# A change to a kernel

A Trainium2 kernel in raw Bass. Each change is traced through the code before it is run; then its result is given, and at the end why.

## The inputs

From the reference program:

~~~python
kernel_name = 'mk_cond_resid_d2_seqx_r2_c152d2'
~~~

The reference program's inputs, by name, type and shape:

~~~text
x: float32 [4, 1024, 1024]
fside_BxSx1_0: float32 [4, 1024, 1]
cond_2048: float32 [4, 1024]
L1_cond_W_emb: float32 [1024, 2048]
L1_cond_b_emb: float32 [2048]
L1_cond_g_norm: float32 [1024]
L1_cond_W_qkv: float32 [1024, 3072]
L1_cond_g_q: float32 [64]
L1_cond_g_k: float32 [64]
L1_cond_W_out: float32 [1024, 1024]
~~~

## The kernel

This version passes the check below. Parts that the changes do not touch are left out, as marked.

~~~python
from contextlib import ExitStack
import concourse.bass as bass
from concourse import mybir
F32 = mybir.dt.float32
F32R = mybir.dt.float32r
BF16 = mybir.dt.bfloat16
I32 = mybir.dt.int32
U8 = mybir.dt.uint8
ALU = mybir.AluOpType
ACT = mybir.ActivationFunctionType
AX = mybir.AxisListType.X
P = 128
LOWEST = -3.4028234663852886e38
SIGN = -2147483648
def wait(e, sem, value):
    if not isinstance(value, int) or value > 0:
        e.wait_ge(sem, value)
def wait_apart(e, sem, value, passed):
    e.wait_ge(sem, value)
    if not isinstance(value, int):
        e.sem_inc(passed, 1)
def cond_block(nc, x, s_in, cond, w_emb, b_emb, g_norm, w_qkv, g_q, g_k, w_out, out, ctx):
    B, N, D = x.shape
    T = N // P
    KT = D // P
    DH = g_q.shape[0]
    HEADS = D // DH
    PAIRS = HEADS // 2
    TOPK = 10240
    STEPS = 32
    UNROLL = 8
    WARM = 12
    EPS = 1e-6
    HALF = N // 2
    CHUNK = T * N // 4
    NC = B * KT
    assert T == 8 and KT == 8 and PAIRS == 8 and HALF == 512 and DH == 64
    def sem(name):
        return ctx.enter_context(nc.semaphore(name))
    def sb(name, shape, dt=F32):
        return ctx.enter_context(nc.sbuf_tensor(name, shape, dt))
    keys = sb("keys", [P, T, N])
    wh = sb("wh", [P, KT, 3, P], F32R)
    pt = sb("pt", [P, 2, N])
    stage = sb("stage", [P, 4, P], F32R)
    sq = sb("sq", [P, 4, DH])
    qkn = sb("qkn", [P, 2, 4, DH])
    otok = sb("otok", [P, T, P])
    ostg = sb("ostg", [P, N])
    trash = sb("trash", [P, CHUNK], U8)
# ... lines 51 to 71 left out
    flip2 = sb("flip2", [P, 2], I32)
    thr_f = thr.bitcast(F32)
    inner = ExitStack()
    xn = inner.enter_context(nc.sbuf_tensor("xn", [P, 2, KT, N], F32R))
    wl = inner.enter_context(nc.sbuf_tensor("wl", [P, KT, 3, P], F32R))
    v2 = inner.enter_context(nc.sbuf_tensor("v2", [P, 2, T, 2, DH + 1], F32))
    heads_t = inner.enter_context(nc.sbuf_tensor("heads_t", [DH + 1, N], F32))
    sB0 = inner.enter_context(nc.sbuf_tensor("sB0", [P, 4, N], F32R))
    sA0 = inner.enter_context(nc.sbuf_tensor("sA0", [P, 4, N], F32R))
    sB1 = inner.enter_context(nc.sbuf_tensor("sB1", [P, 4, N], F32R))
    sA1 = inner.enter_context(nc.sbuf_tensor("sA1", [P, 4, N], F32R))
    inner.close()
    sA, sB = [sA0, sA1], [sB0, sB1]
    wemb_v = sb("wemb", [P, KT, 2 * N])
    wf = sb("wf", [P, KT, 3, P])
    oTt = sb("oTt", [P, 2, KT, P])
    sb("v2_rest", [P, 2 * T * 2 * (DH + 1) - 2 * N])
    xtmp = sb("xtmp", [P, 2, HALF])
    wo = sb("wo", [P, KT, N])
    xin = sb("xin", [P, 2, N])
    xr = sb("xr", [P, 4, N])
# ... lines 93 to 96 left out
    w_full, w_high, w_low = (a[:].rearrange("p k s c -> p (k s c)") for a in (wf, wh, wl))
    tb = eqm
    mask = xr[:].rearrange("p a n -> p (a n)").bitcast(BF16)
    ones = stage[:].rearrange("p a n -> p (a n)").bitcast(BF16)[:, 0:HALF]
    mask_cuts = [0, 3072, 5632, 7168, T * N]
    cond_rows = pt[0:B, :, :]
    xres, yout = pt[:, 0, :], pt[:, 1, :]
    pst = ctx.enter_context(nc.psum_tensor("pst", [P, 4, HALF], F32))
    ppv = ctx.enter_context(nc.psum_tensor("ppv", [P, 2, HALF], F32))
    pax = ctx.enter_context(nc.psum_tensor("pax", [P, 2, HALF], F32))
    paxr = pax[:].bitcast(F32R)
    d_par, d_wemb, d_gqk, d_s, d_tb, d_w, d_wo = (
        sem(n) for n in ("d_par", "d_wemb", "d_gqk", "d_s", "d_tb", "d_w", "d_wo"))
# ... lines 110 to 115 left out
        sem(n) for n in ("c_pool", "c_cst", "c_par", "c_parT", "c_cnd", "c_rows", "c_cndT"))
    k_max, k_key, k_exp, k_diag = sem("k_max"), sem("k_key"), sem("k_exp"), sem("k_diag")
    passed = sem("passed")
    y_mask, y_sum, y_up = sem("y_mask"), sem("y_sum"), sem("y_up")
    z_init, z_cnt, z_sum, z_tot, z_up = (sem(n) for n in ("z_init", "z_cnt", "z_sum", "z_tot", "z_up"))
    f_dve, f_tri, f_x1, f_sq, f_rs, f_xr, f_xt, f_ev = (
        sem(n) for n in ("f_dve", "f_tri", "f_x1", "f_sq", "f_rs", "f_xr", "f_xt", "f_ev"))
    a_qkv, a_sq, a_v, a_ss, a_rs, a_hi, a_lo, a_tr, a_ev, a_row, a_g, a_qk = (
        sem(n) for n in ("a_qkv", "a_sq", "a_v", "a_ss", "a_rs", "a_hi", "a_lo", "a_tr", "a_ev", "a_row", "a_g", "a_qk"))
    m_s, m_mx, m_cb, m_row, m_ev = (sem(n) for n in ("m_s", "m_mx", "m_cb", "m_row", "m_ev"))
    t_st, t_ex, t_pv, t_mv, t_tk, t_rl, t_on, t_ot, t_oe = (
        sem(n) for n in ("t_st", "t_ex", "t_pv", "t_mv", "t_tk", "t_rl", "t_on", "t_ot", "t_oe"))
    o_wi, o_mm, o_add = sem("o_wi"), sem("o_mm"), sem("o_add")
    d_ost = sem("d_ost")
    d_oin = [sem(f"d_oin{t}") for t in range(2)]
    w_h, w_l, f_lo, c_one = (sem(n) for n in ("w_h", "w_l", "f_lo", "c_one"))
    oT_scr = nc.dram_tensor("oT_scr", [D, N], F32, kind="Internal").ap()
    oT_pairs = oT_scr.rearrange("(i p) n -> p i n", p=P)
    x_v = x.rearrange("b (p t) n -> b p t n", t=T)
    out_v = out.rearrange("b (p t) n -> b p t n", t=T)
    wqkv_v = w_qkv.rearrange("(k p) (s i c) -> p k s i c", p=P, s=3, i=PAIRS)
    def qkv_bank(alone, t):
        return ppv[:, 0, :] if alone and t % 2 else pax[:, 0, :]
    def max_banks(alone, j):
        return ppv if alone and (j + j // T) % 2 else pax
    def heads_of(k, t):
        return ostg[:, t * P:(t + 1) * P] if k == KT - 1 else oTt[:, t % 2, k, :]
    CST = 2
    class Sync:
        def __init__(self, e):
            self.e = e
        def setup(self):
# ... lines 148 to 153 left out
            e.dma_start(gqk[:, 0, :], g_q.partition_broadcast(P)).then_inc(d_gqk, 16)
            e.dma_start(gqk[:, 1, :], g_k.partition_broadcast(P)).then_inc(d_gqk, 16)
            e.dma_start(wemb_v[:], w_emb.rearrange("(k p) n -> p k n", p=P)).then_inc(d_wemb, 16)
            self.load_w(0)
            e.sem_inc(d_ost, 16)
        def load_keys(self, b):
            e = self.e
            for t in range(T):
                e.dma_start(keys[:, t, :], x_v[b, :, t, :]).then_inc(d_key[t], 16)
                if t == 0:
                    e.dma_start(tb[:], cond[b, :].partition_broadcast(P)).then_inc(d_tb, 16)
        def load_w(self, i):
            for s in range(3):
                self.e.dma_start(wf[:, :, s, :], wqkv_v[:, :, s, i, :]).then_inc(d_w, 16)
        def search_alone(self, b):
            pass
        def x_tile(self, b, t):
            self.e.dma_start(xin[:, t % 2, :], x_v[b, :, t, :]).then_inc(d_xin[t % 2], 16)
# ... lines 172 to 202 left out
                            self.residual(ob, t + 1, c)
                    if t + 2 < T:
                        self.heads_tile(ob, t + 2)
        def heads_tile(self, b, t):
            e = self.e
            if t > 1:
                e.wait_ge(o_mm, 2 * T * b + 2 * (t - 1))
            e.dma_start(oTt[:, t % 2, 0:KT - 1, :],
                        oT_pairs[:, 0:KT - 1, t * P:(t + 1) * P]).then_inc(d_oin[t % 2], 16)
        def residual(self, b, t, c):
            self.e.dma_start(xres[:, c * HALF:(c + 1) * HALF],
                             out_v[b, :, t, c * HALF:(c + 1) * HALF]).then_inc(d_res[c], 16)
        def prep_alone(self, b, kb):
            e = self.e
            if kb is not None:
                e.wait_ge(f_xr, T * (b + 1))
                self.load_keys(kb)
            e.wait_ge(a_qkv, T * (PAIRS * b + 1))
            self.load_w(1)
        def pair(self, b, i, par, search, prep, first):
            e, gp = self.e, PAIRS * b + i
            if not first:
                for h in range(2):
                    e.wait_ge(t_oe, 2 * (gp - 1) + h + 1)
                    e.dma_start(oT_pairs[:, i - 1, h * HALF:(h + 1) * HALF],
                                ostg[:, h * HALF:(h + 1) * HALF]).then_inc(d_ost, 16)
            if prep:
                wait_apart(e, a_qkv, T * (gp + 2), passed)
                self.load_w((i + 2) % PAIRS)
            else:
                e.wait_ge(t_pv, CST + 2 * T * gp)
                e.dma_start(wo[:], w_out.rearrange("(k p) n -> p k n", p=P)).then_inc(d_wo, 16)
        def finish(self):
            for c in range(2):
                self.e.wait_ge(d_y[c], 16 * T * B)
                self.e.wait_ge(d_x1[c], 16 * T // 2 * B)
    class Pool:
        def __init__(self, e):
            self.e = e
        def setup(self):
# ... lines 243 to 255 left out
            e.wait_ge(a_g, 1)
            for t in range(T):
                self.keys_tile(0, t)
            self.split_w(0)
        def split_w(self, n):
            e = self.e
            for c in range(3):
                cols = slice(c * N, (c + 1) * N)
                e.wait_ge(w_h, 3 * n + c + 1)
                e.tensor_tensor(w_low[:, cols], w_full[:, cols], w_high[:, cols].bitcast(F32),
                                ALU.subtract).then_inc(w_l, 1)
        def keys_tile(self, b, t):
            e, k = self.e, T * b + t
            wait_apart(e, k_key, 3 * k + 3, passed)
            e.affine_select(out=keys[:, t, :], in_=keys[:, t, :], compare_op=ALU.not_equal, fill=LOWEST,
                            base=t, pattern=[[-1, N]], channel_multiplier=T).then_inc(k_diag, 1)
            wait_apart(e, k_diag, k + 1, passed)
        def search_alone(self, b):
            pass
        def boundary(self, ob, fb):
# ... lines 276 to 278 left out
            for t in range(T):
# ... lines 280 to 284 left out
                if t % 4 == 3:
                    for k in range(KT):
                        m = 2 * KT * fb + KT * (t // 4) + k
                        cols = slice(t // 4 * HALF, (t // 4 + 1) * HALF)
                        e.wait_ge(f_ev, m + 1)
                        e.tensor_tensor(xn[:, 1, k, cols], xtmp[:, k % 2, :], xn[:, 0, k, cols].bitcast(F32),
                                        ALU.subtract).then_inc(f_lo, 1)
        def prep_tile(self, gp, t):
            e, u = self.e, T * gp + t
            cols = slice(4 * (t % 2), 4 * (t % 2) + 4)
            st, qk = stage, qkn[:, t % 2]
            wait_apart(e, a_ss, u + 1, passed)
            e.tensor_scalar(rs[:, cols], ss[:, cols], 1.0 / DH, EPS, ALU.mult, ALU.add).then_inc(a_rs, 1)
            e.wait_ge(a_rs, 4 * u + 1)
            e.tensor_tensor(rs[:, cols], rs[:, cols], half4[:], ALU.pow).then_inc(a_rs, 1)
            wait_apart(e, a_qk, u + 1, passed)
            e.wait_ge(a_rs, 4 * u + 2)
            e.tensor_tensor(qk, qk, rs[:, cols].unsqueeze(2).broadcast_to([P, 4, DH]), ALU.mult).then_inc(a_rs, 1)
            e.wait_ge(a_rs, 4 * u + 3)
            e.tensor_tensor(qk[:, 0:2, :], qk[:, 0:2, :], gain_qk[:].unsqueeze(1).broadcast_to([P, 2, DH]),
                            ALU.mult).then_inc(a_rs, 1)
            if not isinstance(u, int) or u > 0:
                wait_apart(e, a_tr, u, passed)
            wait_apart(e, a_rs, 4 * u + 4, passed)
            e.tensor_copy(st[:, 0:2, 0:DH], qk[:, 0:2, :])
            e.tensor_copy(st[:, 2:4, DH:P], qk[:, 2:4, :]).then_inc(a_hi, 1)
        def prep_rows(self, gp, par, tiles):
            e = self.e
            wait_apart(e, a_qkv, T * gp + 1, passed)
            wait_apart(e, a_hi, tiles, passed)
            wait_apart(e, w_l, 3 * (gp + 1), passed)
            e.memset(sA[par][DH:DH + 1, 0:2, :].bitcast(F32), 0.0).then_inc(a_row, 1)
            e.memset(sA[par][DH:DH + 1, 2:4, :].bitcast(F32), -1.0).then_inc(a_row, 1)
            wait_apart(e, a_row, 2 * (gp + 1), passed)
        def prep_alone(self, b, kb):
            gp = PAIRS * b
            for t in range(T):
                self.prep_tile(gp, t)
                if t == 0:
                    e = self.e
                    wait_apart(e, a_qkv, T * gp + 1, passed)
                    e.memset(v2[:, :, :, :, DH:DH + 1], 1.0).then_inc(c_one, 1)
                    wait_apart(e, c_one, b + 1, passed)
                    self.prep_rows(gp, 0, T * gp + 1)
                if kb is not None and t > 0:
                    self.keys_tile(kb, t - 1)
            if kb is not None:
                self.keys_tile(kb, T - 1)
            self.split_w(gp + 1)
        def pair(self, b, i, par, search, prep, first):
            e, gp = self.e, PAIRS * b + i
            if prep:
                self.prep_rows(gp + 1, 1 - par, T * (gp + 1))
            else:
                wait_apart(e, d_wo, 16 * (b + 1), passed)
                for k in range(KT):
                    cols = slice(k * P, (k + 1) * P)
                    w = e.tensor_tensor(wo[:, k, cols], wo[:, k, cols], ident, ALU.add)
                w.then_inc(o_wi, 1)
            for t in range(T):
                if prep:
                    self.prep_tile(gp + 1, t)
            if prep:
                self.split_w(gp + 2)
        def finish(self):
            pass
    class Scalar:
        def __init__(self, e):
            self.e = e
        def setup(self):
# ... lines 355 to 358 left out
            e.activation(carry[:], half4[:, 0:1], ACT.Copy).then_inc(t_ex, CST)
            e.wait_ge(c_par, 1)
            e.activation(paramsT[:], pax[:, 0, 0:NC + 24], ACT.Copy).then_inc(c_parT, 1)
            for c in range(3):
                self.split_w(0, c)
        def split_w(self, n, c):
            e, cols = self.e, slice(c * N, (c + 1) * N)
            e.wait_ge(d_w, 48 * (n + 1))
            e.activation(w_high[:, cols], w_full[:, cols], ACT.Copy).then_inc(w_h, 1)
        def keys_tile(self, b, t):
            e, k = self.e, T * b + t
            e.wait_ge(k_max, 2 * k + 2)
            e.activation(keys[:, t, :], keys[:, t, :], ACT.Exp, bias=knm[:, t:t + 1],
                         accum_out=kz[:, t:t + 1]).then_inc(k_exp, 1)
        def search_alone(self, b):
            pass
        def boundary(self, ob, fb):
# ... lines 376 to 379 left out
            if fb is not None:
                for g in range(2):
# ... lines 382 to 395 left out
                    for k in range(KT):
                        m = 2 * KT * fb + KT * g + k
                        wait_apart(e, f_xt, m + 1, passed)
                        e.activation(xn[:, 0, k, g * HALF:(g + 1) * HALF], ppv[:, k % 2, :], ACT.Identity,
                                     scale=gain[:, k, bass.ds(fb, 1)], bias=gain[:, KT + k, bass.ds(fb, 1)])
                        if not isinstance(m, int) or m > 1:
                            wait_apart(e, f_lo, m - 1, passed)
                        e.activation(xtmp[:, k % 2, :], ppv[:, k % 2, :], ACT.Identity,
                                     scale=gain[:, k, bass.ds(fb, 1)],
                                     bias=gain[:, KT + k, bass.ds(fb, 1)]).then_inc(f_ev, 1)
            if ob is not None:
# ... lines 407 to 413 left out
        def prep_tile(self, gp, par, t, alone=False, z=None):
            e, u = self.e, T * gp + t
            bank = qkv_bank(alone, t)
            e.wait_ge(a_qkv, u + 1)
            if z is not None:
                self.search_tot(z)
            wait(e, a_ss, u)
            e.activation(sq[:].rearrange("p h d -> p (h d)"), bank[:, 0:4 * DH], ACT.Square).then_inc(a_sq, 1)
            wait(e, a_lo, u - 1)
            e.activation(qkn[:, t % 2].rearrange("p h d -> p (h d)"), bank[:, 0:4 * DH], ACT.Copy).then_inc(a_qk, 1)
            e.activation(v2[:, par, t, :, 0:DH], bank[:, 4 * DH:6 * DH].rearrange("p (h d) -> p h d", h=2),
                         ACT.Copy).then_inc(a_v, 1)
        def stack_tile(self, gp, par, t):
            e, u = self.e, T * gp + t
            e.wait_ge(a_tr, u + 1)
            src = pax[:, 1, :].rearrange("p (h c) -> p h c", h=4)
            cols = slice(t * P, (t + 1) * P)
            e.activation(sB[par][:, :, cols], src, ACT.Copy)
            e.activation(sA[par][0:DH, 2:4, cols], src[DH:P, 2:4, :], ACT.Copy)
            e.activation(sA[par][0:DH, 0:2, cols], src[0:DH, 0:2, :], ACT.Copy).then_inc(a_ev, 1)
        def max_row(self, gp, par, hh):
            e = self.e
            e.wait_ge(m_row, 2 * gp + hh + 1)
            e.activation(sA[par][DH:DH + 1, hh, :], pax[DH:DH + 1, :, :].rearrange("p a b -> p (a b)"),
                         ACT.Copy).then_inc(m_ev, 1)
        def exp(self, gp, hh, kt):
            e, w = self.e, T * (2 * gp + hh) + kt
            e.wait_ge(t_st, w + 1)
            e.wait_ge(t_pv, CST + w - 1)
            e.activation(pt[:, kt % 2, :], pst[:, 2 * (kt % 2):2 * (kt % 2) + 2, :].rearrange("p a b -> p (a b)"),
                         ACT.Exp, scale=DH ** -0.5).then_inc(t_ex, 1)
        def out_move(self, gp, hh):
            e, g = self.e, 2 * gp + hh
            e.wait_ge(t_pv, CST + T * (g + 1))
            e.activation(heads_t[:], ppv[0:DH + 1, :, :].rearrange("p a b -> p (a b)"), ACT.Copy).then_inc(t_mv, 1)
        def out_rows(self, gp, h, stored):
            e = self.e
            wait_apart(e, t_ot, 2 * gp + h + 1, passed)
            if stored is not None:
                e.wait_ge(d_ost, 32 * stored + 16)
            e.activation(ostg[:, h * HALF:(h + 1) * HALF], pax[:, 1, :], ACT.Copy).then_inc(t_oe, 1)
        def prep_alone(self, b, kb):
            gp = PAIRS * b
            for t in range(T):
                self.prep_tile(gp, 0, t, True)
                if kb is not None:
                    self.keys_tile(kb, t)
                if t > 1:
                    self.stack_tile(gp, 0, t - 2)
            self.stack_tile(gp, 0, T - 2)
            self.stack_tile(gp, 0, T - 1)
            for c in range(3):
                self.split_w(gp + 1, c)
            self.max_row(gp, 0, 0)
        def pair(self, b, i, par, search, prep, first):
            gp = PAIRS * b + i
            self.exp(gp, 0, 0)
            self.max_row(gp, par, 1)
            for t in range(T):
                if t < T - 1:
                    self.exp(gp, 0, t + 1)
                else:
                    self.exp(gp, 1, 0)
                    self.out_move(gp, 0)
                if t == 0 and not first:
                    self.out_rows(gp - 1, 0, (PAIRS - 1) * b + i - 1)
                if prep:
                    if t > 1:
                        self.stack_tile(gp + 1, 1 - par, t - 2)
                    self.prep_tile(gp + 1, 1 - par, t, z=step_before(b, i, t) if search else None)
                elif search and t in (0, 4):
                    self.search_tot(step_before(b, i, t // 2))
                if t == 0 and not first:
                    self.out_rows(gp - 1, 1, None)
            for t in range(T):
                if t < T - 1:
                    self.exp(gp, 1, t + 1)
                if search and not prep and t in (0, 4, 7):
                    self.search_tot(STEPS * b + 4 * i + {0: 1, 4: 2, 7: 3}[t])
                if prep and t < 2:
                    self.stack_tile(gp + 1, 1 - par, T - 2 + t)
                if prep and t == T // 2:
                    self.max_row(gp + 1, 1 - par, 0)
                if prep and t in (3, 5, 6):
                    self.split_w(gp + 2, (3, 5, 6).index(t))
            self.out_move(gp, 1)
        def finish(self):
            pass
    class Vector:
        def __init__(self, e):
            self.e = e
# ... lines 505 to 673 left out
        def row_max(self, gp, j, alone=False):
# ... lines 675 to 693 left out
        def prep_alone(self, b, kb):
            gp = PAIRS * b
            for t in range(T):
                if kb is not None:
                    self.keys_first(kb, t)
                self.prep_sums(gp, t)
                if t > 0:
                    self.prep_split(gp, t - 1)
                if kb is not None and t > 0:
                    self.keys_last(kb, t - 1)
            self.prep_split(gp, T - 1)
            if kb is not None:
                self.keys_last(kb, T - 1)
            for j in range(2 * T):
                self.row_max(gp, j, True)
        def pair(self, b, i, par, search, prep, first):
            gp = PAIRS * b + i
            if search and first:
                self.search_init(b + 1)
            z = STEPS * b + 4 * i
            for t in range(T):
                before = step_before(b, i, t) if search else None
                if prep:
                    self.prep_sums(gp + 1, t)
                    if t == T - 1:
                        self.normalise(gp, 0)
                    if t > 0:
                        self.prep_split(gp + 1, t - 1)
                    if before is not None:
                        self.search_update(before)
                    if search:
                        self.search_count(z + t // 2, 2 * (t % 2))
                    if t == T - 1:
                        self.prep_split(gp + 1, t)
                    if search:
                        self.search_count(z + t // 2, 2 * (t % 2) + 1)
                else:
                    if t == T // 2:
                        self.normalise(gp, 0)
                    if before is not None:
                        self.search_update(before)
                    if search:
                        self.search_count(z + t // 2, 2 * (t % 2))
                        self.search_count(z + t // 2, 2 * (t % 2) + 1)
            if search and not prep:
                self.search_update(z + 3)
            if prep:
                for j in range(2 * T):
                    self.row_max(gp + 1, j)
            self.normalise(gp, 1)
        def finish(self):
            pass
    class Tensor:
        def __init__(self, e):
            self.e = e
# ... lines 749 to 829 left out
            i.then_inc(o_mm, 1)
        def prep_tile(self, gp, t, alone=False, z=None):
            e, u = self.e, T * gp + t
            if t == 0:
                e.wait_ge(w_l, 3 * (gp + 1))
            elif t > 1 or not alone:
                e.wait_ge(a_v, u - 1 if alone else u)
            for k in range(KT):
                for m, (a, w) in enumerate(((0, wh), (0, wl), (1, wh))):
                    i = e.matmul(qkv_bank(alone, t)[:, 0:6 * DH], xn[:, a, k, t * P:(t + 1) * P],
                                 w[:, k, :, :].rearrange("p s c -> p (s c)"), start=(k == 0 and m == 0),
                                 stop=(k == KT - 1 and m == 2))
            i.then_inc(a_qkv, 1)
            if z is not None:
                self.search_sum(z)
        def search_sum(self, z):
            e = self.e
            e.wait_ge(z_cnt, CST + 4 * z + 4)
            e.matmul(pax[:, 0, 6 * DH:6 * DH + 4], allp[:], cnt[:, 0:4], start=True, stop=True).then_inc(z_sum, 1)
        def transpose_tile(self, gp, t):
            e, u = self.e, T * gp + t
            e.wait_ge(a_lo, u + 1)
            if t > 0:
                e.wait_ge(a_ev, u)
            for h in range(4):
                i = e.transpose(paxr[:, 1, h * P:(h + 1) * P], stage[:, h, :], identr[:])
            i.then_inc(a_tr, 1)
        def score_max(self, gp, par, j, alone=False):
# ... lines 858 to 871 left out
        def max_row(self, gp, hh):
            e = self.e
            e.wait_ge(m_cb, 2 * gp + hh + 1)
            for q in range(T):
                i = e.matmul(pax[0:DH + 1, q // 4, (q % 4) * P:(q % 4 + 1) * P], mz[:, hh, q:q + DH + 1],
                             identr[:], start=True, stop=True)
            i.then_inc(m_row, 1)
        def scores(self, gp, par, hh, kt):
            e, w = self.e, T * (2 * gp + hh) + kt
            if kt == 0:
                e.wait_ge(m_ev, 2 * gp + hh + 1)
            e.wait_ge(t_ex, CST + w - 1)
            for m, (op, k) in enumerate(((sA[par], DH + 1), (sB[par], P))):
                for c in range(2):
                    i = e.matmul(pst[:, 2 * (kt % 2) + c, :], op[0:k, 2 + hh, kt * P:(kt + 1) * P],
                                 op[0:k, hh, c * HALF:(c + 1) * HALF], start=(m == 0), stop=(m == 1),
                                 skip_group_check=True)
            i.then_inc(t_st, 1)
        def values(self, gp, par, hh, kt, between=None, first=None):
            e, w = self.e, T * (2 * gp + hh) + kt
            if kt == 0:
                if first is not None:
                    e.wait_ge(c_one, first)
                e.wait_ge(t_on, CST + 2 * gp + hh)
            e.wait_ge(t_ex, CST + w + 1)
            for c in range(2):
                i = e.matmul(ppv[0:DH + 1, c, :], v2[:, par, kt, hh, :], pt[:, kt % 2, c * HALF:(c + 1) * HALF],
                             start=(kt == 0), stop=(kt == T - 1))
                if c == 0 and between is not None:
                    between()
            i.then_inc(t_pv, 1)
        def out_tokens(self, gp, hh):
            e, g = self.e, 2 * gp + hh
# ... lines 905 to 919 left out
        def prep_alone(self, b, kb):
            e, gp = self.e, PAIRS * b
            wait(e, t_oe, 2 * gp)
            e.wait_ge(f_lo, 2 * KT * (b + 1))
            if isinstance(gp, int) and gp == 0:
                e.wait_ge(c_cndT, 2)
                e.wait_ge(d_gqk, 32)
            for t in range(T):
                self.prep_tile(gp, t, True)
                if t > 1:
                    self.transpose_tile(gp, t - 2)
            self.transpose_tile(gp, T - 2)
            self.transpose_tile(gp, T - 1)
            for j in range(2 * T):
                self.score_max(gp, 0, j, True)
                if j == T:
                    self.max_row(gp, 0)
        def pair(self, b, i, par, search, prep, first):
            e, gp = self.e, PAIRS * b + i
            self.scores(gp, par, 0, 0)
            if not first:
                self.out_tokens(gp - 1, 1)
            self.max_row(gp, 1)
            for t in range(T):
                if t < T - 1:
                    self.scores(gp, par, 0, t + 1)
                else:
                    self.scores(gp, par, 1, 0)
                self.values(gp, par, 0, t, first=b + 1 if first and t == 0 else None)
                if t == 0:
                    e.wait_ge(m_ev, 2 * gp + 2)
                    if not first:
                        self.out_rows(gp - 1, 0)
                if prep and t > 1:
                    if t == 2 and not first:
                        e.wait_ge(t_oe, 2 * gp)
                    self.transpose_tile(gp + 1, t - 2)
                if prep:
                    self.prep_tile(gp + 1, t, z=step_before(b, i, t) if search else None)
                elif search and t in (0, 4):
                    self.search_sum(step_before(b, i, t // 2))
                if t == 0 and not first:
                    self.out_rows(gp - 1, 1)
            gaps = ["row" if n == 9 else (n if n < 8 else n - 2 if n > 9 else None)
                    for n in range(3 * T - 6)] if prep else [None] * (3 * T - 6)
            def fill():
                what = gaps.pop(0)
                if what == "row":
                    self.max_row(gp + 1, 0)
                elif what is not None:
                    self.score_max(gp + 1, 1 - par, what)
            self.out_tokens(gp, 0)
            self.scores(gp, par, 1, 1)
            if prep:
                self.transpose_tile(gp + 1, T - 2)
            self.scores(gp, par, 1, 2)
            self.values(gp, par, 1, 0)
            if search and not prep:
                self.search_sum(STEPS * b + 4 * i + 1)
            if prep:
                self.transpose_tile(gp + 1, T - 1)
            self.values(gp, par, 1, 1)
            fill()
            for t in range(2, T):
                if t < T - 1:
                    self.scores(gp, par, 1, t + 1)
                    fill()
                self.values(gp, par, 1, t, fill)
                fill()
                if search and not prep and t in (4, 7):
                    self.search_sum(STEPS * b + 4 * i + {4: 2, 7: 3}[t])
        def finish(self):
            pass
    F_STEPS = 8 + 4 * T
    def step_before(b, i, t):
        if t % 2 or (isinstance(i, int) and i == 0 and t == 0):
            return None
        return STEPS * b + 4 * i + t // 2 - 1
# ... lines 998 to 1014 left out
        def _(e):
            program(Sync(e))
# ... lines 1017 to 1028 left out
NAMES = ["x", "fside_BxSx1_0", "cond_2048", "L1_cond_W_emb", "L1_cond_b_emb", "L1_cond_g_norm",
         "L1_cond_W_qkv", "L1_cond_g_q", "L1_cond_g_k", "L1_cond_W_out"]
def kernel(**inputs):
# ... lines 1032 to 1036 left out
    for name in NAMES:
        a = np.ascontiguousarray(inputs[name])
        arrays[f"in_{name}"] = a
        args.append(nc.dram_tensor(f"in_{name}", a.shape, mybir.dt.from_np(a.dtype), kind="ExternalInput").ap())
    args.append(nc.dram_tensor("out_x", arrays["in_x"].shape, F32, kind="ExternalOutput").ap())
# ... lines 1042 to 1046 left out
~~~

## The check

Each version is built for the chip and then run in the instruction-level simulator with its race detector on. The run must end, and the outputs must be finite and agree with the reference within bounds. A version can fail by a data race, a semaphore race, a deadlock, NaN or inf, wrong values, a read of memory that it has not written, or a refusal by the build. The simulator fills memory that was never written with NaN and refuses most reads of bytes that still belong to an earlier tile.

## Change 1, to the kernel above

~~~diff
--- before.py
+++ after.py
@@ -41,10 +41,9 @@
         return ctx.enter_context(nc.sbuf_tensor(name, shape, dt))
     keys = sb("keys", [P, T, N])
     wh = sb("wh", [P, KT, 3, P], F32R)
-    pt = sb("pt", [P, 2, N])
     stage = sb("stage", [P, 4, P], F32R)
     sq = sb("sq", [P, 4, DH])
-    qkn = sb("qkn", [P, 2, 4, DH])
+    qkn = sb("qkn", [P, 2, 6, DH])
     otok = sb("otok", [P, T, P])
     ostg = sb("ostg", [P, N])
     trash = sb("trash", [P, CHUNK], U8)
@@ -72,21 +71,31 @@
     flip2 = sb("flip2", [P, 2], I32)
     thr_f = thr.bitcast(F32)
     inner = ExitStack()
-    xn = inner.enter_context(nc.sbuf_tensor("xn", [P, 2, KT, N], F32R))
+    xh = inner.enter_context(nc.sbuf_tensor("xh", [P, KT, N], F32R))
+    xl = inner.enter_context(nc.sbuf_tensor("xl", [P, 3, KT, P], F32R))
+    vh = inner.enter_context(nc.sbuf_tensor("vh", [P, 2, T, 2, DH + 1], F32R))
+    vl = inner.enter_context(nc.sbuf_tensor("vl", [P, 2, T, 2, DH], F32R))
+    ph = inner.enter_context(nc.sbuf_tensor("ph", [P, 2, N], F32R))
+    heads_t = inner.enter_context(nc.sbuf_tensor("heads_t", [DH + 1, N], F32))
     wl = inner.enter_context(nc.sbuf_tensor("wl", [P, KT, 3, P], F32R))
-    v2 = inner.enter_context(nc.sbuf_tensor("v2", [P, 2, T, 2, DH + 1], F32))
-    heads_t = inner.enter_context(nc.sbuf_tensor("heads_t", [DH + 1, N], F32))
+    pl = inner.enter_context(nc.sbuf_tensor("pl", [P, 2, N], F32R))
     sB0 = inner.enter_context(nc.sbuf_tensor("sB0", [P, 4, N], F32R))
     sA0 = inner.enter_context(nc.sbuf_tensor("sA0", [P, 4, N], F32R))
     sB1 = inner.enter_context(nc.sbuf_tensor("sB1", [P, 4, N], F32R))
     sA1 = inner.enter_context(nc.sbuf_tensor("sA1", [P, 4, N], F32R))
     inner.close()
+    inner = ExitStack()
+    inner.enter_context(nc.sbuf_tensor("below_v", [P, KT * N + 3 * N], F32))
+    oTt = inner.enter_context(nc.sbuf_tensor("oTt", [P, 2, KT, P], F32))
+    inner.enter_context(nc.sbuf_tensor("above_v", [P, 3 * N + 32], F32))
+    xlo = inner.enter_context(nc.sbuf_tensor("xlo", [P, 4, HALF], F32R))
+    inner.close()
     sA, sB = [sA0, sA1], [sB0, sB1]
     wemb_v = sb("wemb", [P, KT, 2 * N])
+    sb("spare", [P, 32])
+    xtmp = sb("xtmp", [P, 4, HALF])
     wf = sb("wf", [P, KT, 3, P])
-    oTt = sb("oTt", [P, 2, KT, P])
-    sb("v2_rest", [P, 2 * T * 2 * (DH + 1) - 2 * N])
-    xtmp = sb("xtmp", [P, 2, HALF])
+    pf = sb("pf", [P, 2, N])
     wo = sb("wo", [P, KT, N])
     xin = sb("xin", [P, 2, N])
     xr = sb("xr", [P, 4, N])
@@ -99,8 +108,8 @@
     mask = xr[:].rearrange("p a n -> p (a n)").bitcast(BF16)
     ones = stage[:].rearrange("p a n -> p (a n)").bitcast(BF16)[:, 0:HALF]
     mask_cuts = [0, 3072, 5632, 7168, T * N]
-    cond_rows = pt[0:B, :, :]
-    xres, yout = pt[:, 0, :], pt[:, 1, :]
+    cond_rows = pf[0:B, :, :]
+    xres, yout = pf[:, 0, :], pf[:, 1, :]
     pst = ctx.enter_context(nc.psum_tensor("pst", [P, 4, HALF], F32))
     ppv = ctx.enter_context(nc.psum_tensor("ppv", [P, 2, HALF], F32))
     pax = ctx.enter_context(nc.psum_tensor("pax", [P, 2, HALF], F32))
@@ -120,16 +129,23 @@
     z_init, z_cnt, z_sum, z_tot, z_up = (sem(n) for n in ("z_init", "z_cnt", "z_sum", "z_tot", "z_up"))
     f_dve, f_tri, f_x1, f_sq, f_rs, f_xr, f_xt, f_ev = (
         sem(n) for n in ("f_dve", "f_tri", "f_x1", "f_sq", "f_rs", "f_xr", "f_xt", "f_ev"))
-    a_qkv, a_sq, a_v, a_ss, a_rs, a_hi, a_lo, a_tr, a_ev, a_row, a_g, a_qk = (
-        sem(n) for n in ("a_qkv", "a_sq", "a_v", "a_ss", "a_rs", "a_hi", "a_lo", "a_tr", "a_ev", "a_row", "a_g", "a_qk"))
+    a_qkv, a_sq, a_vh, a_vs, a_ss, a_rs, a_hi, a_lo, a_tr, a_ev, a_row, a_g, a_qk = (
+        sem(n) for n in ("a_qkv", "a_sq", "a_vh", "a_vs", "a_ss", "a_rs", "a_hi", "a_lo", "a_tr", "a_ev", "a_row",
+                         "a_g", "a_qk"))
     m_s, m_mx, m_cb, m_row, m_ev = (sem(n) for n in ("m_s", "m_mx", "m_cb", "m_row", "m_ev"))
-    t_st, t_ex, t_pv, t_mv, t_tk, t_rl, t_on, t_ot, t_oe = (
-        sem(n) for n in ("t_st", "t_ex", "t_pv", "t_mv", "t_tk", "t_rl", "t_on", "t_ot", "t_oe"))
+    t_st, t_eh, t_ex, t_lo, t_pv, t_mv, t_tk, t_rl, t_on, t_ot, t_oe = (
+        sem(n) for n in ("t_st", "t_eh", "t_ex", "t_lo", "t_pv", "t_mv", "t_tk", "t_rl", "t_on", "t_ot", "t_oe"))
     o_wi, o_mm, o_add = sem("o_wi"), sem("o_mm"), sem("o_add")
     d_ost = sem("d_ost")
     d_oin = [sem(f"d_oin{t}") for t in range(2)]
     w_h, w_l, f_lo, c_one = (sem(n) for n in ("w_h", "w_l", "f_lo", "c_one"))
+    d_wst, d_w2 = sem("d_wst"), sem("d_w2")
+    d_xst = [sem(f"d_xst{r}") for r in range(4)]
+    d_xl = [sem(f"d_xl{r}") for r in range(3)]
     oT_scr = nc.dram_tensor("oT_scr", [D, N], F32, kind="Internal").ap()
+    xl_scr = nc.dram_tensor("xl_scr", [T, P, KT * P], F32, kind="Internal").ap()
+    xl_parts = xl_scr.rearrange("t p (k c) -> p t k c", k=KT)
+    w_scr = nc.dram_tensor("w_scr", [PAIRS, P, 2, KT * 3 * P], F32, kind="Internal").ap()
     oT_pairs = oT_scr.rearrange("(i p) n -> p i n", p=P)
     x_v = x.rearrange("b (p t) n -> b p t n", t=T)
     out_v = out.rearrange("b (p t) n -> b p t n", t=T)
@@ -141,6 +157,7 @@
     def heads_of(k, t):
         return ostg[:, t * P:(t + 1) * P] if k == KT - 1 else oTt[:, t % 2, k, :]
     CST = 2
+    SPLIT_ORDER = [*range(1, PAIRS), 0]
     class Sync:
         def __init__(self, e):
             self.e = e
@@ -154,8 +171,14 @@
             e.dma_start(gqk[:, 0, :], g_q.partition_broadcast(P)).then_inc(d_gqk, 16)
             e.dma_start(gqk[:, 1, :], g_k.partition_broadcast(P)).then_inc(d_gqk, 16)
             e.dma_start(wemb_v[:], w_emb.rearrange("(k p) n -> p k n", p=P)).then_inc(d_wemb, 16)
-            self.load_w(0)
             e.sem_inc(d_ost, 16)
+            for m, i in enumerate(SPLIT_ORDER):
+                wait(e, d_wst, 32 * m)
+                for c in range(3):
+                    e.dma_start(wf[:, :, c, :], wqkv_v[:, :, c, i, :]).then_inc(d_w, 16)
+                e.wait_ge(w_l, 3 * (m + 1))
+                e.dma_start(w_scr[i, :, 0, :], w_high.bitcast(F32)).then_inc(d_wst, 16)
+                e.dma_start(w_scr[i, :, 1, :], w_low.bitcast(F32)).then_inc(d_wst, 16)
         def load_keys(self, b):
             e = self.e
             for t in range(T):
@@ -163,8 +186,19 @@
                 if t == 0:
                     e.dma_start(tb[:], cond[b, :].partition_broadcast(P)).then_inc(d_tb, 16)
         def load_w(self, i):
-            for s in range(3):
-                self.e.dma_start(wf[:, :, s, :], wqkv_v[:, :, s, i, :]).then_inc(d_w, 16)
+            self.e.dma_start(w_high.bitcast(F32), w_scr[i, :, 0, :]).then_inc(d_w2, 16)
+            self.e.dma_start(w_low.bitcast(F32), w_scr[i, :, 1, :]).then_inc(d_w2, 16)
+        def load_xl(self, gp, t):
+            e, u = self.e, T * gp + t
+            wait(e, a_qkv, u - 2)
+            e.dma_start(xl[:, u % 3].rearrange("p k c -> p (k c)").bitcast(F32), xl_scr[t]).then_inc(d_xl[u % 3], 16)
+        def store_xl(self, b, g):
+            e = self.e
+            for k in range(KT):
+                m = 2 * KT * b + KT * g + k
+                e.wait_ge(f_lo, m + 1)
+                e.dma_start(xl_parts[:, 4 * g:4 * g + 4, k, :],
+                            xlo[:, k % 4, :].bitcast(F32).rearrange("p (t c) -> p t c", t=4)).then_inc(d_xst[k % 4], 16)
         def search_alone(self, b):
             pass
         def x_tile(self, b, t):
@@ -203,6 +237,8 @@
                             self.residual(ob, t + 1, c)
                     if t + 2 < T:
                         self.heads_tile(ob, t + 2)
+                if fb is not None and t % 4 == 3:
+                    self.store_xl(fb, t // 4)
         def heads_tile(self, b, t):
             e = self.e
             if t > 1:
@@ -213,21 +249,31 @@
             self.e.dma_start(xres[:, c * HALF:(c + 1) * HALF],
                              out_v[b, :, t, c * HALF:(c + 1) * HALF]).then_inc(d_res[c], 16)
         def prep_alone(self, b, kb):
-            e = self.e
-            if kb is not None:
-                e.wait_ge(f_xr, T * (b + 1))
-                self.load_keys(kb)
-            e.wait_ge(a_qkv, T * (PAIRS * b + 1))
+            e, gp = self.e, PAIRS * b
+            for t in range(T):
+                if t % 4 == 0:
+                    for r in range(4):
+                        e.wait_ge(d_xst[r], 32 * (2 * b + t // 4 + 1))
+                self.load_xl(gp, t)
+                if t == 2 and kb is not None:
+                    e.wait_ge(f_xr, T * (b + 1))
+                    self.load_keys(kb)
+            e.wait_ge(a_qkv, T * (gp + 1))
             self.load_w(1)
         def pair(self, b, i, par, search, prep, first):
             e, gp = self.e, PAIRS * b + i
+            if prep:
+                for t in range(3):
+                    self.load_xl(gp + 1, t)
             if not first:
                 for h in range(2):
                     e.wait_ge(t_oe, 2 * (gp - 1) + h + 1)
                     e.dma_start(oT_pairs[:, i - 1, h * HALF:(h + 1) * HALF],
                                 ostg[:, h * HALF:(h + 1) * HALF]).then_inc(d_ost, 16)
             if prep:
-                wait_apart(e, a_qkv, T * (gp + 2), passed)
+                for t in range(3, T):
+                    self.load_xl(gp + 1, t)
+                e.wait_ge(a_qkv, T * (gp + 2))
                 self.load_w((i + 2) % PAIRS)
             else:
                 e.wait_ge(t_pv, CST + 2 * T * gp)
@@ -256,7 +302,9 @@
             e.wait_ge(a_g, 1)
             for t in range(T):
                 self.keys_tile(0, t)
-            self.split_w(0)
+            e.sem_inc(t_lo, CST)
+            for m in range(PAIRS):
+                self.split_w(m)
         def split_w(self, n):
             e = self.e
             for c in range(3):
@@ -287,12 +335,12 @@
                         m = 2 * KT * fb + KT * (t // 4) + k
                         cols = slice(t // 4 * HALF, (t // 4 + 1) * HALF)
                         e.wait_ge(f_ev, m + 1)
-                        e.tensor_tensor(xn[:, 1, k, cols], xtmp[:, k % 2, :], xn[:, 0, k, cols].bitcast(F32),
+                        e.tensor_tensor(xlo[:, k % 4, :], xtmp[:, k % 4, :], xh[:, k, cols].bitcast(F32),
                                         ALU.subtract).then_inc(f_lo, 1)
-        def prep_tile(self, gp, t):
+        def prep_tile(self, gp, par, t):
             e, u = self.e, T * gp + t
             cols = slice(4 * (t % 2), 4 * (t % 2) + 4)
-            st, qk = stage, qkn[:, t % 2]
+            st, qk, v = stage, qkn[:, t % 2, 0:4], qkn[:, t % 2, 4:6]
             wait_apart(e, a_ss, u + 1, passed)
             e.tensor_scalar(rs[:, cols], ss[:, cols], 1.0 / DH, EPS, ALU.mult, ALU.add).then_inc(a_rs, 1)
             e.wait_ge(a_rs, 4 * u + 1)
@@ -308,44 +356,52 @@
             wait_apart(e, a_rs, 4 * u + 4, passed)
             e.tensor_copy(st[:, 0:2, 0:DH], qk[:, 0:2, :])
             e.tensor_copy(st[:, 2:4, DH:P], qk[:, 2:4, :]).then_inc(a_hi, 1)
+            e.tensor_copy(vh[:, par, t, :, 0:DH], v).then_inc(a_vh, 1)
+            e.wait_ge(a_vh, u + 1)
+            e.tensor_tensor(vl[:, par, t], v, vh[:, par, t, :, 0:DH].bitcast(F32), ALU.subtract).then_inc(a_vs, 1)
+        def low(self, gp, hh, kt):
+            e, w = self.e, T * (2 * gp + hh) + kt
+            e.wait_ge(t_ex, CST + w + 1)
+            e.tensor_tensor(pl[:, kt % 2, :], pf[:, kt % 2, :], ph[:, kt % 2, :].bitcast(F32),
+                            ALU.subtract).then_inc(t_lo, 1)
         def prep_rows(self, gp, par, tiles):
             e = self.e
-            wait_apart(e, a_qkv, T * gp + 1, passed)
-            wait_apart(e, a_hi, tiles, passed)
-            wait_apart(e, w_l, 3 * (gp + 1), passed)
+            e.wait_ge(a_qkv, T * gp + 1)
+            e.wait_ge(a_vs, tiles)
             e.memset(sA[par][DH:DH + 1, 0:2, :].bitcast(F32), 0.0).then_inc(a_row, 1)
             e.memset(sA[par][DH:DH + 1, 2:4, :].bitcast(F32), -1.0).then_inc(a_row, 1)
             wait_apart(e, a_row, 2 * (gp + 1), passed)
         def prep_alone(self, b, kb):
             gp = PAIRS * b
             for t in range(T):
-                self.prep_tile(gp, t)
+                self.prep_tile(gp, 0, t)
                 if t == 0:
                     e = self.e
-                    wait_apart(e, a_qkv, T * gp + 1, passed)
-                    e.memset(v2[:, :, :, :, DH:DH + 1], 1.0).then_inc(c_one, 1)
+                    ones_col = vh[:].bitcast(F32).rearrange("p a t h d -> p (a t h) d")[:, :, DH:DH + 1]
+                    e.memset(ones_col, 1.0).then_inc(c_one, 1)
                     wait_apart(e, c_one, b + 1, passed)
                     self.prep_rows(gp, 0, T * gp + 1)
                 if kb is not None and t > 0:
                     self.keys_tile(kb, t - 1)
             if kb is not None:
                 self.keys_tile(kb, T - 1)
-            self.split_w(gp + 1)
         def pair(self, b, i, par, search, prep, first):
             e, gp = self.e, PAIRS * b + i
-            if prep:
-                self.prep_rows(gp + 1, 1 - par, T * (gp + 1))
-            else:
-                wait_apart(e, d_wo, 16 * (b + 1), passed)
+            self.low(gp, 0, 0)
+            for t in range(T):
+                self.low(gp, (t + 1) // T, (t + 1) % T)
+                if prep:
+                    self.prep_tile(gp + 1, 1 - par, t)
+                    if t == 1:
+                        self.prep_rows(gp + 1, 1 - par, T * (gp + 1) + 2)
+            if not prep:
+                e.wait_ge(d_wo, 16 * (b + 1))
                 for k in range(KT):
                     cols = slice(k * P, (k + 1) * P)
                     w = e.tensor_tensor(wo[:, k, cols], wo[:, k, cols], ident, ALU.add)
                 w.then_inc(o_wi, 1)
-            for t in range(T):
-                if prep:
-                    self.prep_tile(gp + 1, t)
-            if prep:
-                self.split_w(gp + 2)
+            for t in range(1, T):
+                self.low(gp, 1, t)
         def finish(self):
             pass
     class Scalar:
@@ -359,11 +415,13 @@
             e.activation(carry[:], half4[:, 0:1], ACT.Copy).then_inc(t_ex, CST)
             e.wait_ge(c_par, 1)
             e.activation(paramsT[:], pax[:, 0, 0:NC + 24], ACT.Copy).then_inc(c_parT, 1)
-            for c in range(3):
-                self.split_w(0, c)
+            for m in range(PAIRS):
+                for c in range(3):
+                    self.split_w(m, c)
         def split_w(self, n, c):
             e, cols = self.e, slice(c * N, (c + 1) * N)
             e.wait_ge(d_w, 48 * (n + 1))
+            wait(e, d_wst, 32 * n)
             e.activation(w_high[:, cols], w_full[:, cols], ACT.Copy).then_inc(w_h, 1)
         def keys_tile(self, b, t):
             e, k = self.e, T * b + t
@@ -396,11 +454,10 @@
                     for k in range(KT):
                         m = 2 * KT * fb + KT * g + k
                         wait_apart(e, f_xt, m + 1, passed)
-                        e.activation(xn[:, 0, k, g * HALF:(g + 1) * HALF], ppv[:, k % 2, :], ACT.Identity,
+                        e.activation(xh[:, k, g * HALF:(g + 1) * HALF], ppv[:, k % 2, :], ACT.Identity,
                                      scale=gain[:, k, bass.ds(fb, 1)], bias=gain[:, KT + k, bass.ds(fb, 1)])
-                        if not isinstance(m, int) or m > 1:
-                            wait_apart(e, f_lo, m - 1, passed)
-                        e.activation(xtmp[:, k % 2, :], ppv[:, k % 2, :], ACT.Identity,
+                        wait(e, d_xst[k % 4], 16 * (m // 4))
+                        e.activation(xtmp[:, k % 4, :], ppv[:, k % 2, :], ACT.Identity,
                                      scale=gain[:, k, bass.ds(fb, 1)],
                                      bias=gain[:, KT + k, bass.ds(fb, 1)]).then_inc(f_ev, 1)
             if ob is not None:
@@ -420,9 +477,8 @@
             wait(e, a_ss, u)
             e.activation(sq[:].rearrange("p h d -> p (h d)"), bank[:, 0:4 * DH], ACT.Square).then_inc(a_sq, 1)
             wait(e, a_lo, u - 1)
-            e.activation(qkn[:, t % 2].rearrange("p h d -> p (h d)"), bank[:, 0:4 * DH], ACT.Copy).then_inc(a_qk, 1)
-            e.activation(v2[:, par, t, :, 0:DH], bank[:, 4 * DH:6 * DH].rearrange("p (h d) -> p h d", h=2),
-                         ACT.Copy).then_inc(a_v, 1)
+            wait(e, a_vs, u - 1)
+            e.activation(qkn[:, t % 2].rearrange("p h d -> p (h d)"), bank[:, 0:6 * DH], ACT.Copy).then_inc(a_qk, 1)
         def stack_tile(self, gp, par, t):
             e, u = self.e, T * gp + t
             e.wait_ge(a_tr, u + 1)
@@ -440,8 +496,9 @@
             e, w = self.e, T * (2 * gp + hh) + kt
             e.wait_ge(t_st, w + 1)
             e.wait_ge(t_pv, CST + w - 1)
-            e.activation(pt[:, kt % 2, :], pst[:, 2 * (kt % 2):2 * (kt % 2) + 2, :].rearrange("p a b -> p (a b)"),
-                         ACT.Exp, scale=DH ** -0.5).then_inc(t_ex, 1)
+            src = pst[:, 2 * (kt % 2):2 * (kt % 2) + 2, :].rearrange("p a b -> p (a b)")
+            e.activation(ph[:, kt % 2, :], src, ACT.Exp, scale=DH ** -0.5).then_inc(t_eh, 1)
+            e.activation(pf[:, kt % 2, :], src, ACT.Exp, scale=DH ** -0.5).then_inc(t_ex, 1)
         def out_move(self, gp, hh):
             e, g = self.e, 2 * gp + hh
             e.wait_ge(t_pv, CST + T * (g + 1))
@@ -462,8 +519,6 @@
                     self.stack_tile(gp, 0, t - 2)
             self.stack_tile(gp, 0, T - 2)
             self.stack_tile(gp, 0, T - 1)
-            for c in range(3):
-                self.split_w(gp + 1, c)
             self.max_row(gp, 0, 0)
         def pair(self, b, i, par, search, prep, first):
             gp = PAIRS * b + i
@@ -494,8 +549,6 @@
                     self.stack_tile(gp + 1, 1 - par, T - 2 + t)
                 if prep and t == T // 2:
                     self.max_row(gp + 1, 1 - par, 0)
-                if prep and t in (3, 5, 6):
-                    self.split_w(gp + 2, (3, 5, 6).index(t))
             self.out_move(gp, 1)
         def finish(self):
             pass
@@ -830,13 +883,18 @@
             i.then_inc(o_mm, 1)
         def prep_tile(self, gp, t, alone=False, z=None):
             e, u = self.e, T * gp + t
-            if t == 0:
-                e.wait_ge(w_l, 3 * (gp + 1))
+            if t == 0 and gp == 0:
+                e.wait_ge(w_l, 3 * PAIRS)
+            elif t == 0:
+                e.wait_ge(d_w2, 32 * gp)
             elif t > 1 or not alone:
-                e.wait_ge(a_v, u - 1 if alone else u)
-            for k in range(KT):
-                for m, (a, w) in enumerate(((0, wh), (0, wl), (1, wh))):
-                    i = e.matmul(qkv_bank(alone, t)[:, 0:6 * DH], xn[:, a, k, t * P:(t + 1) * P],
+                e.wait_ge(a_qk, u - 1 if alone else u)
+            for m, (a, w) in enumerate(((xh[:, :, t * P:(t + 1) * P], wh), (xh[:, :, t * P:(t + 1) * P], wl),
+                                        (xl[:, u % 3], wh))):
+                if m == 2:
+                    e.wait_ge(d_xl[u % 3], 16 * (u // 3 + 1))
+                for k in range(KT):
+                    i = e.matmul(qkv_bank(alone, t)[:, 0:6 * DH], a[:, k, :],
                                  w[:, k, :, :].rearrange("p s c -> p (s c)"), start=(k == 0 and m == 0),
                                  stop=(k == KT - 1 and m == 2))
             i.then_inc(a_qkv, 1)
@@ -893,12 +951,21 @@
                 if first is not None:
                     e.wait_ge(c_one, first)
                 e.wait_ge(t_on, CST + 2 * gp + hh)
-            e.wait_ge(t_ex, CST + w + 1)
+            if kt == 0:
+                e.wait_ge(a_vs, T * (gp + 1))
+            e.wait_ge(t_eh, w + 1)
             for c in range(2):
-                i = e.matmul(ppv[0:DH + 1, c, :], v2[:, par, kt, hh, :], pt[:, kt % 2, c * HALF:(c + 1) * HALF],
-                             start=(kt == 0), stop=(kt == T - 1))
-                if c == 0 and between is not None:
-                    between()
+                e.matmul(ppv[0:DH + 1, c, :], vh[:, par, kt, hh, :], ph[:, kt % 2, c * HALF:(c + 1) * HALF],
+                         start=(kt == 0), stop=False, skip_group_check=True)
+            for c in range(2):
+                e.matmul(ppv[0:DH, c, :], vl[:, par, kt, hh, :], ph[:, kt % 2, c * HALF:(c + 1) * HALF],
+                         start=False, stop=False, skip_group_check=True)
+            if between is not None:
+                between()
+            e.wait_ge(t_lo, CST + w + 1)
+            for c in range(2):
+                i = e.matmul(ppv[0:DH + 1, c, :], vh[:, par, kt, hh, :], pl[:, kt % 2, c * HALF:(c + 1) * HALF],
+                             start=False, stop=(kt == T - 1), skip_group_check=True)
             i.then_inc(t_pv, 1)
         def out_tokens(self, gp, hh):
             e, g = self.e, 2 * gp + hh
@@ -920,7 +987,7 @@
         def prep_alone(self, b, kb):
             e, gp = self.e, PAIRS * b
             wait(e, t_oe, 2 * gp)
-            e.wait_ge(f_lo, 2 * KT * (b + 1))
+            e.wait_ge(f_ev, 2 * KT * (b + 1))
             if isinstance(gp, int) and gp == 0:
                 e.wait_ge(c_cndT, 2)
                 e.wait_ge(d_gqk, 32)
@@ -960,8 +1027,7 @@
                     self.search_sum(step_before(b, i, t // 2))
                 if t == 0 and not first:
                     self.out_rows(gp - 1, 1)
-            gaps = ["row" if n == 9 else (n if n < 8 else n - 2 if n > 9 else None)
-                    for n in range(3 * T - 6)] if prep else [None] * (3 * T - 6)
+            gaps = [None, *range(T), None, "row", *range(T, 2 * T), None] if prep else [None] * (3 * T - 4)
             def fill():
                 what = gaps.pop(0)
                 if what == "row":
@@ -972,22 +1038,18 @@
             self.scores(gp, par, 1, 1)
             if prep:
                 self.transpose_tile(gp + 1, T - 2)
-            self.scores(gp, par, 1, 2)
-            self.values(gp, par, 1, 0)
-            if search and not prep:
-                self.search_sum(STEPS * b + 4 * i + 1)
-            if prep:
-                self.transpose_tile(gp + 1, T - 1)
-            self.values(gp, par, 1, 1)
-            fill()
-            for t in range(2, T):
-                if t < T - 1:
-                    self.scores(gp, par, 1, t + 1)
+            for t in range(T):
+                self.values(gp, par, 1, t, fill if t > 0 else None)
+                if t == 0 and prep:
+                    self.transpose_tile(gp + 1, T - 1)
+                if t + 2 < T:
+                    self.scores(gp, par, 1, t + 2)
+                if t > 0:
                     fill()
-                self.values(gp, par, 1, t, fill)
-                fill()
-                if search and not prep and t in (4, 7):
-                    self.search_sum(STEPS * b + 4 * i + {4: 2, 7: 3}[t])
+                if t > 1:
+                    fill()
+                if search and not prep and t in (0, 4, 7):
+                    self.search_sum(STEPS * b + 4 * i + {0: 1, 4: 2, 7: 3}[t])
         def finish(self):
             pass
     F_STEPS = 8 + 4 * T
~~~

### Trace

1. The diff, in order.
 - `pt` goes. `qkn` becomes [P,2,6,DH].
 - Inner stack: `xh`, `xl` (3 slots), `vh`, `vl`, `ph`, `heads_t`, `wl`, `pl`, then `sB0..sA1`. A second stack holds `oTt` and `xlo`. The outer stack gains `spare`, a 4-slot `xtmp` and `pf`.
 - New semaphores: a_vh, a_vs, t_eh, t_lo, d_wst, d_w2, d_xst[4], d_xl[3]. New DRAM scratch: xl_scr, w_scr. `a_v` goes.
 - Sync: setup loads and stores all weights, `load_w` reads w_scr, and `load_xl` and `store_xl` are added.
 - Pool: splits V into high and low and makes the low part of P, with rows later. Scalar: exp twice, one copy of six heads. Tensor: term order changes, values takes three products, and the fill schedule is new.

2. Overlay in KiB from the common base.
 - Inner: xh 0-32, xl 32-44, vh 44-52.125, vl to 60.125, ph to 68.125, heads_t to 72.125, wl to 84.125, pl to 92.125, sB0 to 108.125, sA0 to 124.125.
 - Second: oTt 44-52, xlo 64.125-72.125.
 - Outer: wemb 0-64, spare, xtmp 64.125-72.125, wf 72.125-84.125, pf 84.125-92.125, wo 92.125-124.125, xin next.
 - So wf=wl, pf=pl and xtmp=xlo coincide exactly, and each subtract is elementwise in place. Relative to the old layout, 8 KiB leaves, 4 returns inside and 1 goes to qkn. Space shrinks.

3. Are the new operands legal? The DMAs use F32 bitcasts on both sides, so no HWDGE cast arises. `xlo` is viewed p t c with partitions first, as is `xl_parts`. The vh, vl, ph and pl operands are F32R in SBUF, and each output is one 512-column bank. The `vl` product writes 64 partitions after the `vh` product began the group on 65 with `start=True`, so it accumulates as the Trainium skill's PSUM page describes. Pool touches no PSUM. These are legal.

4. The `xl` ring. Tile u uses slot u%3, and the load waits `a_qkv` u-2, so u-3's matmuls are over. Tensor waits 16*(u//3+1): u=0 gives 16, u=3 gives 32, u=8 (slot 2) gives 48, its third load. For `xlo`, m=4 waits d_xst[0] at 16, and m=12 waits 48 after three stores of that slot. `prep_alone` waits 32*(2b+g+1), two stores per slot per group. These counts agree.

5. Exp and low. Scalar for w waits t_pv CST+w-1, so values w-2 have read ph, pl and vh. Pool waits t_ex CST+w+1, after both exps. Tensor waits t_eh w+1 for the high part and t_lo CST+w+1 for the low part; Pool's `e.sem_inc(t_lo, CST)` supplies the offset. At w=0 and w=9 the values match.

6. Could Pool and Tensor lock? Pool at t does low(t+1), then prep_tile(t), which needs transpose t-1. Tensor does that at iteration t+1, after values(t+1), whose low is already done. At t=7 Pool needs transpose 6, which follows scores(1,1) and out_tokens; values(1,0) has its low. Transpose 7 comes after values(1,0), and Scalar's stack 6 needs only exp(1,1). No cycle in the printed lines.

7. The fill list has 1+8+1+1+8+1=20 entries. Calls: two at t=1, three at each of t=2..7, so 20. "row" is index 10, the last fill of t=4, after scores(1,6). Scalar reaches max_row after exp(1,5), and Tensor needs exp(1,6) only at values(1,6). The list empties exactly.

8. V hazards. Scalar reuses qkn after a_lo u-1 and a_vs u-1. Pool writes vh[1-par] after a_ss, whose chain passes a_qkv of gp+1, issued after all of gp-1's values. Tensor's bank wait on a_qk covers the single copy that now includes V. `prep_rows` after t=1 waits a_vs T*(gp+1)+2, already produced. Ones are stored before `c_one`.

9. Symbolic indices: `d_xl[u % 3]` and `gp == 0` need integers. Program lines are left out, so whether b is an integer is not shown. Whether hidden prep_split fits six heads, and whether Sync reaches store_xl at t=3 without needing Scalar's later `ob` part, is also unseen. No verdict rests there.

10. Weight splitting. For m, Sync waits d_wst 32m, loads wf, waits w_l 3(m+1), then stores high and low. Scalar waits d_wst 32n before overwriting w_high. For m=1 both wait 32. For m=7 both wait 224. Inside the loop every store is finished before its source or wf is rewritten.

11. What waits for the stores of m=7, that is pair 0? They bring d_wst to 256. Every use of this new semaphore is in the diff: the waits are 32*m and 32*n, at most 224. Nobody waits 256.

12. First consequence: `prep_alone` at b=0 waits `a_qkv` 8 and calls `load_w(1)`, which writes `w_high` and `w_low`. The m=7 stores read those bytes. a_qkv follows w_l 24, which precedes the stores, so no semaphore joins their completion to the load.

13. Does the shared Sync queue order them? The Trainium skill's DMA page says one engine's queue starts descriptors in order but pipelines them, and that an earlier one may not have finished writing when a later one completes. That partly shelters the read of w_high.

14. Second consequence: pair i=6 calls `load_w(0)`, reading w_scr[0], which the m=7 stores wrote. This is read after write in DRAM on one queue, the case where that page demands the first DMA's completion semaphore. d_w2 counts loads only and cannot stand in. In time the store is long done, so values would be right, but the order is unproven.

15. Load counts otherwise: load_w(1) gives 32 for gp=1, i=6 gives 256 for gp=8, matching `32 * gp`.

16. Weighing: numerics and schedules hold in the visible lines. The one gap found on every schedule is the missing wait for the last pair of weight stores, met first at `load_w(1)` and again at `load_w(0)`. The forecast is a reported data race. The doubt is whether the detector counts same-queue DMAs as ordered; if it does, the version likely passes.

Verdict before the run: it fails with a data race (chance of passing: 47 in 100).

### Result

The version passed the check. It also gave the right result on a Trainium2 chip.

## Why change 1 passed

A near version failed with a data race:

~~~text
RaceCondition: Single-core race (core 0)
WRITE(xlo) without proper synchronization with prior op WRITE(xtmp) which is Activation instruction #47, but this WRITE is only synchronized with Activation instructions through #45.
Prior Instruction I-7345 : ACT Activation out=[dt.float32@xtmp_set+512:[[2048, 128], [1, 512]]] in=[dt.float32@ppv_set+512:[[1024, 128], [1, 512]], dt.float32@gain_set+36:[[64, 128], [1, 1]], dt.float32@gain_set+4:[[64, 128], [1, 1]], 0] func=ActivationFunctionType.Identity  update:S[f_ev]++1
[cut]
~~~

From that version to this one:

~~~diff
--- before.py
+++ after.py
@@ -88,5 +88,5 @@
     inner.enter_context(nc.sbuf_tensor("below_v", [P, KT * N + 3 * N], F32))
     oTt = inner.enter_context(nc.sbuf_tensor("oTt", [P, 2, KT, P], F32))
-    inner.enter_context(nc.sbuf_tensor("above_v", [P, 2 * T * 2 * (2 * DH + 1) - 32], F32))
+    inner.enter_context(nc.sbuf_tensor("above_v", [P, 3 * N + 32], F32))
     xlo = inner.enter_context(nc.sbuf_tensor("xlo", [P, 4, HALF], F32R))
     inner.close()
@@ -140,5 +140,6 @@
     d_oin = [sem(f"d_oin{t}") for t in range(2)]
     w_h, w_l, f_lo, c_one = (sem(n) for n in ("w_h", "w_l", "f_lo", "c_one"))
-    d_wst, d_w2, d_xst = sem("d_wst"), sem("d_w2"), sem("d_xst")
+    d_wst, d_w2 = sem("d_wst"), sem("d_w2")
+    d_xst = [sem(f"d_xst{r}") for r in range(4)]
     d_xl = [sem(f"d_xl{r}") for r in range(3)]
     oT_scr = nc.dram_tensor("oT_scr", [D, N], F32, kind="Internal").ap()
@@ -198,5 +199,5 @@
                 e.wait_ge(f_lo, m + 1)
                 e.dma_start(xl_parts[:, 4 * g:4 * g + 4, k, :],
-                            xlo[:, k % 4, :].bitcast(F32).rearrange("p (t c) -> p t c", t=4)).then_inc(d_xst, 16)
+                            xlo[:, k % 4, :].bitcast(F32).rearrange("p (t c) -> p t c", t=4)).then_inc(d_xst[k % 4], 16)
         def search_alone(self, b):
             pass
@@ -252,5 +253,6 @@
             for t in range(T):
                 if t % 4 == 0:
-                    e.wait_ge(d_xst, 16 * (2 * KT * b + KT * (t // 4 + 1)))
+                    for r in range(4):
+                        e.wait_ge(d_xst[r], 32 * (2 * b + t // 4 + 1))
                 self.load_xl(gp, t)
                 if t == 2 and kb is not None:
@@ -455,5 +457,5 @@
                         e.activation(xh[:, k, g * HALF:(g + 1) * HALF], ppv[:, k % 2, :], ACT.Identity,
                                      scale=gain[:, k, bass.ds(fb, 1)], bias=gain[:, KT + k, bass.ds(fb, 1)])
-                        wait(e, d_xst, 16 * (m - 3))
+                        wait(e, d_xst[k % 4], 16 * (m // 4))
                         e.activation(xtmp[:, k % 4, :], ppv[:, k % 2, :], ACT.Identity,
                                      scale=gain[:, k, bass.ds(fb, 1)],
~~~

The tightest place is the low split of the features. Pool writes `xlo[:, k % 4, :]` from `xtmp[:, k % 4, :]` after only `e.wait_ge(f_ev, m + 1)`. That wait covers Scalar's writes up to tile m, so the two names must cover the same bytes, slot for slot.

From the common base, `below_v` is 44 KiB, `oTt` 8 and `above_v` with `3 * N + 32` words 12.125, so `xlo` starts at 64.125 KiB. On the outer side `wemb` is 64 KiB and `spare` 0.125, so `xtmp` starts there too.

In the near version `above_v` held 4096 words, 16 KiB, which put `xlo` at 68. Its slot 0 then covered the last 0.125 KiB of `xtmp` slot 1, which ends at 68.125. The message names that pair: the prior write is to `xtmp_set+512`, Activation #47, while the `xlo` write is synchronized only through #45. This fits two Activations per tile and a wait that covers m=0 only.

The deciding rule comes from the code's layout and the message: an in-place overlay under a per-tile wait needs equal offsets. Slot reuse is held by `wait(e, d_xst[k % 4], 16 * (m // 4))`. The chip run also gave the right result.

The trace in hindsight. Step 11 is true: no wait on `d_wst` reaches 256. Steps 12 and 14 went wrong in what they drew from it, that the last weight stores are unordered, and step 16 built its forecast of a data race on that. Step 12's "no semaphore joins their completion to the load" assumed that only a DMA's own semaphore can show that it landed. Before `self.load_w(1)`, Sync itself passes `e.wait_ge(d_xst[r], 32 * (2 * b + t // 4 + 1))`, for DMAs it issues after the setup stores. The Trainium skill's DMA page states that a semaphore increment is a strongly ordered write, landing only after every earlier write from that SDMA engine. Both kinds of store have 128 partitions outermost, so each uses all 16 engines. The full `d_xst` counts therefore imply that the m=7 stores have landed, which covers both the overwrite of `w_high` and `w_low` and the later read of `w_scr[0]`. Step 13 gave the pipelining rule correctly but left this one out. The alleged second fault is thus not in the passing version. Step 2 did compute the decisive offsets correctly, but step 16 never named them as the main risk.

To carry over. When a DMA's own final count is never awaited, check whether the issuer waits for the full count of a later DMA that it issued on the same queue and that uses the same SDMA engines. For in-place overlays built from filler tensors, add the offsets in bytes and compare them slot for slot.
